# A change to a kernel

A Trainium2 kernel in Tile. Each change is traced through the code before it is run; then its result is given, and at the end why.

## The reference

~~~python
import numpy as np
import jax
import jax.numpy as jnp
def _softmax(x, axis=-1):
    return jax.nn.softmax(x, axis=axis)
def _gelu(x):
    return jax.nn.gelu(x, approximate=True)
def _silu(x):
    return jax.nn.silu(x)
def _sigmoid(x):
    return jax.nn.sigmoid(x)
def _layernorm(x, axis=-1, eps=1e-5):
    m = jnp.mean(x, axis=axis, keepdims=True)
    v = jnp.var(x, axis=axis, keepdims=True)
    return (x - m) / jnp.sqrt(v + eps)
def _scatter_add(tgt, idx, src, axis=0):
    return tgt.at[idx].add(src)
def _segment_sum(src, seg, n):
    return jax.ops.segment_sum(src, seg, n)
kernel_name = 'mk_adj_resnorm_d1_adj_256_13a3ee'
def setup_inputs(seed: int = 0):
    np.random.seed(seed)
    _w = jnp.asarray
    def _rec_inputs():
        import jax
        import jax.numpy as jnp
        _gk = jax.random.key(seed)
        x = 7.22e-05 + 1 * jax.random.normal(jax.random.fold_in(_gk, 1), (8, 4096, 256), jnp.float32)
        _w = (1.0 + jnp.arange(4096, dtype=jnp.float32)) ** -0.5
        _w = _w / _w.mean()
        _pij = jnp.clip(0.00195312 * _w[:, None] * _w[None, :], 0.0, 1.0)
        _a = jax.random.uniform(jax.random.fold_in(_gk, 2), (4096, 4096)) < _pij
        _a = jnp.logical_or(_a, jnp.swapaxes(_a, -1, -2))
        _a = jnp.logical_or(_a, jnp.eye(4096, dtype=bool))
        _af = _a.astype(jnp.float32)
        _af = _af * jax.random.uniform(jax.random.fold_in(_gk, 3), (4096, 4096), jnp.float32, 0.05, 0.119748)
        adj = _af
        return x, adj
    x, adj = _rec_inputs()
    def _L0_gnn_setup():
        import jax, jax.numpy as jnp
        import numpy as np
        B, N, F_IN, F_OUT = (8, 4096, 256, 256)
        key = jax.random.key(seed)
        k1, k2, k3 = jax.random.split(key, 3)
        H = jax.random.normal(k1, (B, N, F_IN), dtype=jnp.float32)
        W = jax.random.normal(k2, (F_IN, F_OUT), dtype=jnp.float32) * (1.0 / np.sqrt(F_IN))
        A = jax.random.normal(k3, (N, N), dtype=jnp.float32) * (1.414 * np.sqrt(2.0 / (N + N)))
        return {'H': H, 'W': W, 'A': A}
    _L0_gnn_all = _L0_gnn_setup()
    _L0_gnn_in = {k: v for k, v in _L0_gnn_all.items() if k in ('W', )}
    del _L0_gnn_all
    return {
        "x": x,
        "adj": adj,
        "L0_gnn_W": _L0_gnn_in["W"],
    }
def reference(x, adj, L0_gnn_W):
    import jax
    import jax.numpy as jnp
    def _L0_gnn_ref(H, W, A):
        import jax, jax.numpy as jnp
        import numpy as np
        B, N, F_IN, F_OUT = (8, 4096, 256, 256)
        HW = jnp.einsum('bnf,fo->bno', H, W)
        A_norm = jax.nn.relu((A + A.T) * 0.5)
        D = jnp.sum(A_norm, axis=1)
        D_safe = jnp.where(D > 0, D, 1.0)
        d_inv_sqrt = jnp.where(D > 0, D_safe ** (-0.5), 0.0)
        DAD = d_inv_sqrt[:, None] * A_norm * d_inv_sqrt[None, :]
        L_norm = jnp.eye(N, dtype=H.dtype) - DAD
        out = jnp.einsum('nm,bmo->bno', L_norm, HW)
        return jax.nn.relu(out)
    x = _layernorm(x + _L0_gnn_ref(x, L0_gnn_W, adj), axis=-1)
    return x
~~~

## The kernel

This version passes the check below.

~~~python
from contextlib import ExitStack, nullcontext
from itertools import chain
import concourse.bass as bass
import concourse.tile as tile
from concourse import mybir
from concourse.masks import make_identity
from concourse._compat import with_exitstack
F32 = mybir.dt.float32
AF = mybir.ActivationFunctionType
ALU = mybir.AluOpType
AX = mybir.AxisListType
BF16 = mybir.dt.bfloat16
I32 = mybir.dt.int32
U32 = mybir.dt.uint32
KINDS = [3, 1, 2, 4, 8, 12, 5, 10, 9, 6, 0]
ONE = slice(1, 5)
OFFERS = [
    (0, (1, 4), (3, 12)),
    (0, (2, 8), (3, 12)),
    (1, (1, 2), (5, 10)),
    (1, (4, 8), (5, 10)),
    (2, (1, 2), (9, 6)),
    (2, (4,), (6,)),
    (2, (8,), (9,)),
]
SEQ = [1, 2, 3, 4, 5, 6, 7, 0, *range(8, 16)]
HUB = {0, 1, 3, 6, *range(8, 15)}
CAPS = [
    [2, 3, 3, 3, 2, 1, 2, 1, 2, 1, 6],
    [1, 3, 3, 3, 2, 1, 1, 1, 2, 1, 4],
    [1, 3, 3, 2, 2, 1, 2, 2, 1, 1, 3],
    [1, 3, 3, 3, 2, 1, 1, 1, 1, 1, 2],
    [1, 3, 3, 2, 2, 2, 1, 1, 1, 1, 2],
    [1, 3, 3, 2, 2, 1, 1, 1, 1, 1, 2],
    [1, 3, 3, 2, 2, 1, 1, 1, 1, 1, 1],
    [1, 3, 3, 2, 2, 1, 1, 1, 1, 0, 2],
    [1, 1, 2, 2, 2, 1, 1, 1, 2, 1, 1],
    [1, 2, 2, 2, 2, 1, 1, 1, 1, 1, 1],
    [1, 2, 2, 2, 2, 1, 1, 1, 1, 1, 1],
    [1, 2, 2, 2, 2, 0, 1, 1, 1, 1, 1],
    [1, 2, 2, 2, 2, 1, 1, 1, 1, 0, 1],
    [1, 2, 2, 2, 2, 1, 1, 1, 1, 0, 1],
    [1, 1, 2, 2, 2, 1, 1, 1, 1, 0, 1],
    [0, 4, 4, 0, 0, 0, 0, 0, 0, 0, 1],
]
@with_exitstack
def kernel_body(
    ctx: ExitStack,
    tc: tile.TileContext,
    x: bass.AP,
    adj: bass.AP,
    w: bass.AP,
    out: bass.AP,
):
    nc = tc.nc
    B, N, F = x.shape
    FO = w.shape[1]
    P = 128
    S = 512
    A = S // P
    NS = N // S
    NB = N // P
    FC = F // P
    G = B * FO
    NU = NB // 2
    Q = 64
    QU = 4
    HOLD = 10
    RING = 12
    EPS = 1e-5
    NK = len(KINDS)
    tiles = [sum(caps) for caps in CAPS]
    first = [[sum(caps[:k]) for k in range(NK)] for caps in CAPS]
    mid = KINDS.index(4), KINDS.index(5)
    tmax = max(tiles)
    const = ctx.enter_context(tc.tile_pool(name="const", bufs=1))
    dram = ctx.enter_context(tc.tile_pool(name="dram", bufs=1, space=bass.MemoryType.DRAM))
    ident = const.tile([P, P], F32, name="ident")
    make_identity(nc, ident)
    w_sb = const.tile([P, FC, FO], F32, name="w_sb")
    nc.scalar.dma_start(w_sb, w.rearrange("(c p) o -> p c o", p=P))
    part = const.tile([P, NB, N // Q], F32, name="part")
    neg_half = const.tile([P, NB], F32, name="neg_half")
    nc.vector.memset(neg_half, -0.5)
    e = const.tile([P, NB], F32, name="e")
    r = const.tile([P, NB], F32, name="r")
    minus_r = const.tile([P, NB], F32, name="minus_r")
    a_dram = dram.tile([N + 1, N], F32, name="a_dram")
    g_dram = dram.tile([N + 1, G], F32, name="g_dram")
    zero = const.tile([NB, P], F32, name="zero")
    nc.vector.memset(zero, 0.0)
    nc.scalar.dma_start(a_dram[N : N + 1, :].rearrange("o (k q) -> (o k) q", q=P), zero)
    nc.scalar.dma_start(g_dram[N : N + 1, :].rearrange("o (k q) -> (o k) q", q=P), zero[: G // P])
    psum = ctx.enter_context(tc.tile_pool(name="psum", bufs=4, space=bass.MemoryType.PSUM))
    ipool = ctx.enter_context(tc.tile_pool(name="ipool", bufs=2))
    lists = {}
    lower = const.tile([P, P], BF16, name="lower")
    ones = const.tile([P, P], BF16, name="ones")
    nc.vector.memset(ones, 1.0)
    nc.gpsimd.affine_select(
        lower, ones, pattern=[[1, P]], compare_op=ALU.is_gt, fill=0.0, base=0, channel_multiplier=-1
    )
    iota_q = const.tile([P, P], F32, name="iota_q")
    nc.gpsimd.iota(
        iota_q, pattern=[[1, P]], base=0, channel_multiplier=0, allow_small_or_imprecise_dtypes=True
    )
    iota_p = const.tile([P, 1], F32, name="iota_p")
    nc.gpsimd.iota(
        iota_p, pattern=[[0, 1]], base=0, channel_multiplier=1, allow_small_or_imprecise_dtypes=True
    )
    jval = const.tile([P, NB], F32, name="jval")
    nc.gpsimd.iota(
        jval, pattern=[[1, NB]], base=-NB, channel_multiplier=0, allow_small_or_imprecise_dtypes=True
    )
    carry = const.tile([P, NK, NB], F32, name="carry")
    nc.vector.memset(carry, 1.0)
    nc.vector.memset(carry[:, :, 0:1], 0.0)
    kinds = const.tile([P, NK], F32, name="kinds")
    limit = const.tile([P, NU, NK], F32, name="limit")
    base = const.tile([P, NU, NK], F32, name="base")
    for k in range(NK):
        nc.gpsimd.memset(kinds[:, k : k + 1], float(KINDS[k] or -1))
        for u in range(NU):
            nc.gpsimd.memset(limit[:, u, k : k + 1], float(CAPS[u][k] * P))
            nc.gpsimd.memset(base[:, u, k : k + 1], float(first[u][k] * P + 1))
    own = const.tile([P, QU, 2], F32, name="own")
    nc.vector.memset(own, 0.0)
    for s in range(QU):
        h = slice((s % 2) * Q, (s % 2 + 1) * Q)
        nc.vector.memset(own[h, s, s // 2 : s // 2 + 1], 1.0)
    over = const.tile([P, NU], F32, name="over")
    def blocks(u):
        return min(2, NB - 1 - 2 * u)
    plan = {}
    def scan(tot, low, n, name):
        incl = ipool.tile([P, n], F32, tag=f"incl{n}", name=f"incl_{name}", bufs=1)
        nc.vector.tensor_tensor_scan(
            incl, carry.rearrange("p k m -> p (k m)")[:, :n], tot, 0.0, ALU.mult, ALU.add
        )
        pos = ipool.tile([P, n], F32, tag=f"pos{n}", name=f"pos_{name}", bufs=1)
        nc.vector.tensor_sub(pos, incl, tot)
        nc.vector.tensor_add(pos, pos, low)
        return pos, incl
    def patterns(u):
        used = ipool.tile([P, QU, NB], F32, tag="used", name=f"used_{u}", bufs=1)
        nb = blocks(u)
        if nb == 1:
            nc.vector.memset(used, 0.0)
        lo = (2 * u + 1) * 2
        nc.vector.tensor_scalar(
            used[:, : 2 * nb],
            part[:, :, lo : lo + 2 * nb].rearrange("p m s -> p s m"),
            0.0,
            None,
            ALU.is_gt,
        )
        diag = used[:, :, 2 * u + 1 : 2 * u + 1 + nb]
        nc.vector.tensor_tensor(diag, diag, own[:, :, :nb], ALU.max)
        two = ipool.tile([P, 2, NB], F32, tag="two", name=f"two_{u}", bufs=1)
        uv = used.rearrange("p (b h) m -> p b h m", b=2)
        nc.vector.scalar_tensor_tensor(two, uv[:, :, 1], 2.0, uv[:, :, 0], ALU.mult, ALU.add)
        pat = ipool.tile([P, NB], F32, tag="pat", name=f"pat_{u}")
        nc.vector.scalar_tensor_tensor(pat, two[:, 1], 4.0, two[:, 0], ALU.mult, ALU.add)
        if u in HUB:
            nc.vector.memset(pat[:, :1], 0.0)
        kind = ipool.tile([P, NK, NB], BF16, tag="kind", name=f"kind_{u}")
        nc.vector.tensor_tensor(
            kind,
            pat.unsqueeze(1).to_broadcast([P, NK, NB]),
            kinds.unsqueeze(2).to_broadcast([P, NK, NB]),
            ALU.is_equal,
        )
        plan[u] = pat, kind
    def count(u, tot, low):
        kind = plan[u][1].rearrange("p k m -> p (k m)")
        nc.tensor.matmul(tot, lhsT=ones, rhs=kind, start=True, stop=True)
        nc.tensor.matmul(low, lhsT=lower, rhs=kind, start=True, stop=True)
    def at_once(*kinds):
        at = [KINDS.index(k) for k in kinds]
        return slice(at[0], at[-1] + 1, at[-1] - at[0] or 1)
    def place(u, tot, low):
        pat, kind = plan[u]
        pos, incl = scan(tot, low, NK * NB, f"k{u}")
        yield
        pos = pos.rearrange("p (k m) -> p k m", k=NK)
        n = ONE.stop - ONE.start
        total = ipool.tile([P, NK], F32, tag="total", name=f"total_{u}", bufs=1)
        nc.vector.tensor_copy(total, incl.rearrange("p (k m) -> p k m", k=NK)[:, :, NB - 1])
        free = ipool.tile([P, NK], F32, tag="free", name=f"free_{u}", bufs=1)
        nc.vector.tensor_tensor(free, total, limit[:, u], ALU.min)
        nc.vector.tensor_add(free, free, base[:, u])
        nc.vector.tensor_tensor(total, total, limit[:, u], ALU.max)
        ends = ipool.tile([P, NK], F32, tag="ends", name=f"ends_{u}", bufs=1)
        nc.vector.tensor_add(ends, base[:, u], limit[:, u])
        upto = ipool.tile([P, 4, n], F32, tag="upto", name=f"upto_{u}", bufs=1)
        nc.vector.tensor_copy(upto[:, 0], limit[:, u, ONE])
        off = ipool.tile([P, 4, n], F32, tag="off", name=f"off_{u}", bufs=1)
        nc.vector.tensor_copy(off[:, 0], base[:, u, ONE])
        for s, ones_, twos in OFFERS:
            k, t = at_once(*ones_), at_once(*twos)
            c = slice(k.start - ONE.start, k.stop - ONE.start, k.step)
            nc.vector.tensor_sub(off[:, s + 1, c], free[:, t], upto[:, s, c])
            nc.vector.tensor_sub(upto[:, s + 1, c], ends[:, t], off[:, s + 1, c])
            nc.vector.tensor_tensor(upto[:, s + 1, c], upto[:, s + 1, c], total[:, k], ALU.min)
            nc.vector.tensor_add(free[:, t], upto[:, s + 1, c], off[:, s + 1, c])
        upper = ipool.tile([P, NK], F32, tag="upper", name=f"upper_{u}", bufs=1)
        nc.vector.tensor_copy(upper, limit[:, u])
        nc.vector.tensor_copy(upper[:, ONE], upto[:, 3])
        fits = ipool.tile([P, NK, NB], F32, tag="fits", name=f"fits_{u}", bufs=1)
        nc.vector.tensor_tensor(
            fits, pos, upper.unsqueeze(2).to_broadcast([P, NK, NB]), ALU.is_lt
        )
        step = ipool.tile([P, 3, n], F32, tag="step", name=f"step_{u}", bufs=1)
        nc.vector.tensor_sub(step, off[:, 1:], off[:, :3])
        way = ipool.tile([P, n, NB], F32, tag="way", name=f"way_{u}", bufs=1)
        for s in range(3):
            more = way if s == 0 else ipool.tile([P, QU, NB], F32, tag="used", name=f"more_{u}_{s}", bufs=1)
            nc.vector.tensor_tensor(
                more, pos[:, ONE], upto[:, s].unsqueeze(2).to_broadcast([P, n, NB]), ALU.is_ge
            )
            nc.vector.tensor_tensor(
                more, more, step[:, s].unsqueeze(2).to_broadcast([P, n, NB]), ALU.mult
            )
            if s > 0:
                nc.vector.tensor_add(way, way, more)
        nc.vector.tensor_add(pos[:, ONE], pos[:, ONE], way)
        nc.vector.tensor_tensor(fits, fits, kind, ALU.mult)
        nc.vector.tensor_tensor(
            pos, pos, base[:, u].unsqueeze(2).to_broadcast([P, NK, NB]), ALU.add
        )
        nc.vector.tensor_tensor(pos, pos, fits, ALU.mult)
        slot = ipool.tile([P, NB], F32, tag="slot", name=f"slot_{u}", bufs=4)
        nc.vector.tensor_reduce(slot, pos.rearrange("p k m -> p m k"), AX.X, ALU.add)
        none = ipool.tile([P, NB], F32, tag="none", name=f"none_{u}", bufs=1)
        nc.vector.tensor_scalar(none, slot, 0.0, None, ALU.is_equal)
        rest = ipool.tile([P, NB], BF16, tag="rest", name=f"rest_{u}", bufs=4)
        nc.vector.scalar_tensor_tensor(rest, pat, 0.0, none, ALU.is_gt, ALU.mult)
        plan[u] = slot, rest
    def count_rest(u, tot, low):
        rest = plan[u][1]
        nc.tensor.matmul(tot, lhsT=ones, rhs=rest, start=True, stop=True)
        nc.tensor.matmul(low, lhsT=lower, rhs=rest, start=True, stop=True)
    def place_rest(u, tot, low):
        slot, rest = plan[u]
        pos, incl = scan(tot, low, NB, f"r{u}")
        yield
        room = CAPS[u][KINDS.index(0)] * P
        nc.vector.tensor_scalar(over[:, u : u + 1], incl[:, NB - 1 : NB], float(room), None, ALU.is_gt)
        fits = ipool.tile([P, NB], F32, tag="fits1", name=f"fits1_{u}", bufs=1)
        nc.vector.scalar_tensor_tensor(fits, pos, float(room), rest, ALU.is_lt, ALU.mult)
        nc.vector.scalar_tensor_tensor(
            pos, pos, float(first[u][KINDS.index(0)] * P + 1), fits, ALU.add, ALU.mult
        )
        nc.vector.tensor_add(slot, slot, pos)
        ip = ipool.tile([P, NB], I32, tag="ip", name=f"ip_{u}", bufs=1)
        nc.vector.tensor_scalar(ip, slot, -1.0, None, ALU.add)
        digit = ipool.tile([P, NB], I32, tag="digit", name=f"digit_{u}", bufs=1)
        at = ipool.tile([P, 2, NB], F32, tag="at", name=f"at_{u}", bufs=4)
        nc.vector.tensor_single_scalar(digit, ip, 7, ALU.arith_shift_right)
        nc.vector.tensor_copy(at[:, 0], digit)
        nc.vector.tensor_single_scalar(digit, ip, P - 1, ALU.bitwise_and)
        nc.vector.tensor_copy(at[:, 1], digit)
        plan[u] = at
    def spread(u, hot, inn, val):
        at, t = plan[u], tiles[u]
        plan[u] = hot, val
        for m in range(0, NB, NB // 4):
            ms = slice(m, m + NB // 4)
            nc.vector.tensor_tensor(
                hot[:, ms],
                iota_q.unsqueeze(1).to_broadcast([P, NB // 4, P]),
                at[:, 1, ms].unsqueeze(2).to_broadcast([P, NB // 4, P]),
                ALU.is_equal,
            )
            yield
        nc.vector.tensor_tensor(
            inn[:, :, :t],
            iota_q[:, :t].unsqueeze(1).to_broadcast([P, NB, t]),
            at[:, 0, :].unsqueeze(2).to_broadcast([P, NB, t]),
            ALU.is_equal,
        )
        nc.vector.tensor_tensor(
            val[:, :, 0, :t], inn[:, :, :t], jval.unsqueeze(2).to_broadcast([P, NB, t]), ALU.mult
        )
        nc.vector.tensor_scalar(val[:, :, 1, :t], inn[:, :, :t], iota_p, None, ALU.mult)
    def collect(u, pl):
        hot, val = plan[u]
        for m in range(NB):
            nc.tensor.matmul(
                pl,
                lhsT=hot[:, m, :],
                rhs=val[:, m, :, : tiles[u]],
                start=(m == 0),
                stop=(m == NB - 1),
            )
    def index(u, pl):
        t = tiles[u]
        low = ipool.tile([P, tmax], F32, tag="low", name=f"low_{u}")
        nc.vector.tensor_copy(low[:, :t], pl[:, 1, :])
        nc.vector.scalar_tensor_tensor(low[:, :t], pl[:, 0, :], float(P), low[:, :t], ALU.mult, ALU.add)
        gi = ipool.tile([P, tmax], U32, tag="gi", name=f"gi_{u}", bufs=3)
        nc.vector.tensor_scalar(gi[:, :t], low[:, :t], float(N), None, ALU.add)
        ai = ipool.tile([P, tmax], U32, tag="ai", name=f"ai_{u}", bufs=3)
        m0, m1 = first[u][mid[0]], first[u][mid[1]]
        if blocks(u) == 1:
            m0 = m1 = t
        for ts, n, k in (
            (slice(0, m0), NB, 2 * u + 1),
            (slice(m0, m1), NB, 2 * u + 2),
            (slice(m1, t), NU, u),
        ):
            if ts.start == ts.stop:
                continue
            nc.vector.tensor_scalar(
                ai[:, ts], low[:, ts], float(n), float(N * n + k), ALU.mult, ALU.add
            )
        plan[u] = gi, ai
        yield
    def run(steps):
        for _ in steps:
            pass
    blocks_pool = ctx.enter_context(tc.tile_pool(name="adj", bufs=4))
    with (
        tc.tile_pool(name="sym", bufs=3) as spool,
        tc.tile_pool(name="xin", bufs=2) as xpool,
        tc.tile_pool(name="stat1", bufs=2) as stat1,
        ExitStack() as holds,
    ):
        hpool = {
            m: holds.enter_context(tc.tile_pool(name=f"hold_{m}", bufs=1)) for m in range(NB - HOLD, NB)
        }
        strips = holds.enter_context(tc.tile_pool(name="strips", bufs=10))
        def load_adj(i, j):
            t = blocks_pool.tile([P, A, S], F32, tag="adj", name=f"adj_{i}_{j}")
            nc.sync.dma_start(
                t,
                adj[i * S : (i + 1) * S, j * S : (j + 1) * S].rearrange("(a p) s -> p a s", p=P),
            )
            return t
        def symmetrise(i, j, tij, tji, sym):
            for a in range(A):
                pt = psum.tile([P, S], F32, tag="b0", name=f"tr_{i}_{j}_{a}")
                for c in range(A):
                    ins = nc.tensor.transpose(
                        pt[:, c * P : (c + 1) * P], tji[:, c, a * P : (a + 1) * P], ident
                    )
                done_pe.append(ins.ins)
                nc.vector.tensor_add(sym[:, a, :], pt, tij[:, a, :])
                yield
        def keep(i, j, sym, diag):
            nc.scalar.activation(sym, sym, AF.Relu, scale=0.5)
            nc.vector.tensor_reduce(
                part[:, i * A : (i + 1) * A, j * S // Q : (j + 1) * S // Q],
                sym.rearrange("p a (c q) -> p a c q", q=Q),
                AX.X,
                ALU.add,
            )
            nc.scalar.dma_start(
                a_dram[i * S : (i + 1) * S, j * S : (j + 1) * S].rearrange("(a p) s -> p a s", p=P), sym
            )
            if i == j:
                for a in range(A):
                    nc.gpsimd.tensor_copy(diag[:, a, :], sym[:, a, a * P : (a + 1) * P])
        def degrees(i):
            ms = slice(i * A, (i + 1) * A)
            deg = stat1.tile([P, A], F32, tag="deg", name=f"deg_{i}")
            none = stat1.tile([P, A], F32, tag="none", name=f"none_{i}")
            nc.vector.tensor_reduce(deg, part[:, ms, :], AX.X, ALU.add)
            nc.vector.tensor_scalar(none, deg, 0.0, None, ALU.is_le)
            nc.vector.tensor_add(e[:, ms], deg, none)
            nc.gpsimd.tensor_tensor(r[:, ms], e[:, ms], neg_half[:, :A], ALU.pow)
            nc.vector.tensor_scalar(minus_r[:, ms], r[:, ms], -1.0, None, ALU.mult)
        def lower_diagonal(i, diag):
            ms = slice(i * A, (i + 1) * A)
            minus_e = stat1.tile([P, A], F32, tag="minus_e", name=f"minus_e_{i}")
            nc.vector.tensor_scalar(minus_e, e[:, ms], -1.0, None, ALU.mult)
            for a in range(A):
                m = i * A + a
                nc.vector.scalar_tensor_tensor(
                    diag[:, a, :], ident, minus_e[:, a : a + 1], diag[:, a, :], ALU.mult, ALU.add
                )
                nc.gpsimd.dma_start(
                    a_dram[m * P : (m + 1) * P, m * P : (m + 1) * P], diag[:, a, :]
                )
        held = {}
        lead = [psum.tile([P, S], F32, tag="b1", name=f"lead_{c}") for c in range(G // S)]
        done = []
        done_pe = []
        waiting = []
        loads = []
        def load(t, source):
            with tc.issue_after(loads[-1]) if loads else nullcontext():
                loads.append(nc.gpsimd.dma_start(t, source).ins)
        def fetch(m):
            t = strips.tile([P, P], F32, tag="strip", name=f"strip_{m}")
            load(t, a_dram[m * P : (m + 1) * P, :P])
            return t
        def multiply(m, g, strip):
            for c in range(G // S):
                nc.tensor.matmul(
                    lead[c],
                    lhsT=strip,
                    rhs=g[:, c * S : (c + 1) * S],
                    start=not done,
                    stop=len(done) == NB - 1,
                    skip_group_check=True,
                )
                yield
            done.append(m)
        def form(m, known, alone=False):
            H = B // 2
            xin = []
            for h in range(2):
                t = xpool.tile([P, H, F], F32, tag="xin", name=f"xin_{m}_{h}", bufs=3)
                source = x[h * H : (h + 1) * H, m * P : (m + 1) * P, :].rearrange("b p f -> p b f")
                if alone:
                    load(t, source)
                else:
                    nc.sync.dma_start(t, source)
                xin.append(t)
            xt = xpool.tile([P, B, FC, P], F32, tag="xt", name=f"xt_{m}", bufs=1)
            for b in range(0, B, 2):
                pt = psum.tile([P, 2, FC, P], F32, tag="b0", name=f"xtr_{m}_{b}")
                for k in range(2):
                    for c in range(FC):
                        nc.tensor.transpose(pt[:, k, c, :], xin[b // H][:, b % H + k, c * P : (c + 1) * P], ident)
                nc.scalar.copy(xt[:, b : b + 2], pt)
                yield
            if known:
                g = xpool.tile([P, G], F32, tag="g", name=f"gt_{m}")
            else:
                g = hpool[m].tile([P, G], F32, name=f"held_{m}")
            for b in range(0, B, 2):
                pg = psum.tile([P, 2 * FO], F32, tag="b0", name=f"pg_{m}_{b}")
                for k in range(2):
                    for c in range(FC):
                        ins = nc.tensor.matmul(
                            pg[:, k * FO : (k + 1) * FO],
                            lhsT=xt[:, b + k, c, :],
                            rhs=w_sb[:, c, :],
                            start=(c == 0),
                            stop=(c == FC - 1),
                        )
                done_pe.append(ins.ins)
                to = g[:, b * FO : (b + 2) * FO]
                if known:
                    nc.scalar.mul(to, pg, r[:, m : m + 1])
                else:
                    nc.scalar.copy(to, pg)
                yield
            if known:
                nc.scalar.dma_start(g_dram[m * P : (m + 1) * P, :], g)
                waiting.append((m, g, fetch(m)))
            else:
                held[m] = g
        def release(m):
            g = held.pop(m)
            if m % 2:
                nc.vector.tensor_scalar(g, g, r[:, m : m + 1], None, ALU.mult)
            else:
                nc.scalar.mul(g, g, r[:, m : m + 1])
            nc.scalar.dma_start(g_dram[m * P : (m + 1) * P, :], g)
            waiting.append((m, g, fetch(m)))
        diags = {}
        def release_all(i):
            for m in range(i * A, (i + 1) * A):
                if m in held:
                    release(m)
            lower_diagonal(i, diags.pop(i))
        known, early = [], list(range(NB - HOLD, NB))
        credit = 0.0
        due = []
        def run_due(flush=False):
            for d in due:
                d[0] -= 1
            while due and (flush or due[0][0] <= 0):
                _, fn, args = due.pop(0)
                fn(*args)
        def count_place(u):
            tot = psum.tile([P, NK * NB], F32, tag="b0", name=f"tot_{u}")
            low = psum.tile([P, NK * NB], F32, tag="b0", name=f"low_{u}")
            count(u, tot, low)
            run(place(u, tot, low))
        def count_place_rest(u):
            pr = psum.tile([P, 2, NB], F32, tag="b0", name=f"pr_{u}")
            count_rest(u, pr[:, 0], pr[:, 1])
            run(place_rest(u, pr[:, 0], pr[:, 1]))
        def collect_index(u):
            pl = psum.tile([P, 2, tiles[u]], F32, tag="b0", name=f"pl_{u}")
            collect(u, pl)
            run(index(u, pl))
        def spread_early(u):
            hot = spool.tile([P, A, S], F32, tag="sym", name=f"hot_{u}")
            mixed = blocks_pool.tile([P, A, S], F32, tag="adj", name=f"mixed_{u}")
            mixed = mixed.rearrange("p a s -> p (a s)")
            n = NB * tmax
            return spread(
                u,
                hot.rearrange("p a s -> p (a s)").bitcast(BF16).rearrange("p (m q) -> p m q", q=P),
                mixed[:, :n].rearrange("p (m t) -> p m t", t=tmax),
                mixed[:, n : 2 * n].bitcast(BF16).rearrange("p (m k t) -> p m k t", k=2, t=tmax),
            )
        for i in range(NS):
            diag = stat1.tile([P, A, P], F32, tag="diag", name=f"diag_{i}")
            for j in range(i, NS):
                tij = load_adj(i, j)
                tji = load_adj(j, i) if j > i else tij
                parts = [(i, j, tij, tji)] + ([(j, i, tji, tij)] if j > i else [])
                parts = [(p, spool.tile([P, A, S], F32, tag="sym", name=f"sym_{p[0]}_{p[1]}")) for p in parts]
                credit += (1.0 if j > i else 0.5) * (1 if i < 4 else 2)
                beside = [multiply(*args) for args in waiting]
                waiting.clear()
                products = len(beside)
                some = i < NS - 2 or i == j
                while some and credit >= 1.0 and (known or early):
                    beside.append(form(known.pop(0), True, i >= 4) if known else form(early.pop(0), False))
                    credit -= 1.0
                    some = i < NS - 2
                credit = min(credit, 1.0)
                for p, sym in parts:
                    for _ in symmetrise(*p, sym):
                        pass
                if i == NS - 1:
                    release_all(i - 1)
                    beside = beside[products:] + beside[:products]
                for n, b in enumerate(beside):
                    with tc.issue_after(done_pe[-1]) if i == NS - 1 and n < 2 else nullcontext():
                        for _ in b:
                            pass
                for (rows, cols, _, _), sym in parts:
                    keep(rows, cols, sym, diag)
                run_due()
            degrees(i)
            diags[i] = diag
            if i != NS - 2:
                release_all(i)
            known += range(i * A, min((i + 1) * A, NB - HOLD))
            if i == 1:
                for n, u in enumerate(SEQ[:2]):
                    patterns(u)
                    due += [[2 + n, count_place, (u,)], [4 + n, count_place_rest, (u,)]]
                due.sort(key=lambda d: d[0])
            elif i == 2:
                for n, u in enumerate(SEQ[2:4]):
                    patterns(u)
                    due.append([1 + n, count_place, (u,)])
                due.append([3, count_place_rest, (SEQ[2],)])
            elif i < 5 and i > 2:
                pieces = spread_early(SEQ[i - 3])
                for n in range(5):
                    due.append([1 + n // 2, next, (pieces, None)])
                due.append([4, collect_index, (SEQ[i - 3],)])
        run_due(True)
        for m in known:
            for _ in form(m, True):
                pass
        for args in sorted(waiting, key=lambda args: args[0] >= NB - HOLD):
            for _ in multiply(*args):
                pass
    def residual(i, engine):
        xr = blocks_pool.tile([P, B, F], F32, tag="adj", name=f"xr_{i}")
        engine.dma_start(xr, x[:, i * P : (i + 1) * P, :].rearrange("b p f -> p b f"))
        return xr
    def evict(i, py, ypool):
        y = ypool.tile([P, B, FO], F32, tag="y", name=f"y_{i}", bufs=1)
        for c in range(G // S):
            nc.scalar.activation(
                y.rearrange("p b o -> p (b o)")[:, c * S : (c + 1) * S],
                py[c],
                AF.Relu,
                scale=minus_r[:, i : i + 1],
            )
        return y
    def moments(i, y, z, stat):
        nc.vector.tensor_add(z, z, y)
        return statistics(i, z, stat)
    def statistics(i, z, stat, tag=""):
        n = z.shape[1]
        stats = stat.tile([P, n, 6], F32, tag=f"stats{n}", name=f"stats_{i}{tag}")
        mv = stat.tile([P, n, 2], F32, tag=f"mv{n}", name=f"mv_{i}{tag}")
        rstd = stat.tile([P, n], F32, tag=f"rstd{n}", name=f"rstd_{i}{tag}")
        for b in range(n):
            nc.vector.bn_stats(stats[:, b, :], z[:, b, :])
        for b in range(n):
            nc.vector.bn_aggr(mv[:, b, :], stats[:, b, :])
        nc.vector.tensor_scalar(rstd, mv[:, :, 1], EPS, None, ALU.add)
        return mv, rstd
    def inverse_root(i, v, stat):
        n = v.shape[1]
        half = stat.tile([P, n], F32, tag="half", name=f"half_{i}")
        bits = stat.tile([P, n], I32, tag="bits", name=f"bits_{i}")
        root = stat.tile([P, n], F32, tag="root", name=f"root_{i}")
        nc.vector.tensor_single_scalar(bits, v.bitcast(I32), 1, ALU.arith_shift_right)
        nc.vector.tensor_copy(half, bits)
        nc.vector.tensor_scalar(root.bitcast(I32), half, -1.0, float(0x5F3759DF), ALU.mult, ALU.add)
        for _ in range(3):
            nc.vector.tensor_mul(half, root, root)
            nc.vector.scalar_tensor_tensor(half, half, -0.5, v, ALU.mult, ALU.mult)
            nc.vector.scalar_tensor_tensor(root, half, 1.5, root, ALU.add, ALU.mult)
        return root
    def normalise(i, z, mv, rstd):
        for b in range(B):
            nc.vector.tensor_scalar(
                z[:, b, :],
                z[:, b, :],
                mv[:, b, 0:1],
                rstd[:, b : b + 1],
                ALU.subtract,
                ALU.mult,
            )
        nc.sync.dma_start(out[:, i * P : (i + 1) * P, :].rearrange("b p f -> p b f"), z)
    a_rows = a_dram.rearrange("j (c q) -> (j c) q", q=P)
    a_pairs = a_dram.rearrange("j (c q) -> (j c) q", q=2 * P)
    def targets(u, kind):
        if kind == 0:
            kind = 15 if blocks(u) == 2 else 3
        out = []
        for b in range(2):
            h = kind >> 2 * b & 3
            if h:
                out.append((b, {1: slice(0, Q), 2: slice(Q, P), 3: slice(0, P)}[h]))
        return out
    def steps_of(u):
        of = {k: list(range(f, f + c)) for k, f, c in zip(KINDS, first[u], CAPS[u])}
        groups = []
        for one, two in ((1, 2), (0, None), (3, None), (6, None), (9, None), (5, 10), (12, None), (4, 8)):
            a, b = of[one], of.get(two, [])
            groups.append(
                [[(k, ts[n]) for k, ts in ((one, a), (two, b)) if n < len(ts)] for n in range(max(len(a), len(b)))]
            )
        few, all_rows = groups[:2]
        all_rows += [[(0, -1)]] * (u in HUB)
        if len(all_rows) < 4:
            return few + all_rows + list(chain.from_iterable(groups[2:]))
        mixed = [s for n in range(max(len(few), len(all_rows))) for s in few[n : n + 1] + all_rows[n : n + 1]]
        return mixed + list(chain.from_iterable(groups[2:]))
    with (
        tc.tile_pool(name="ypool", bufs=2) as ypool,
        tc.tile_pool(name="rows", bufs=RING + 2) as apool,
        ExitStack() as gath,
    ):
        ring = [
            gath.enter_context(tc.tile_pool(name=f"gath_{k}", bufs=1)).tile([P, G], F32, name=f"g{k}")
            for k in range(RING)
        ]
        hub = gath.enter_context(tc.tile_pool(name="hub", bufs=1)).tile([P, G], F32, name="g_hub")
        hub_loads = []
        ring_tiles = []
        lpool = gath.enter_context(tc.tile_pool(name="spread", bufs=1))
        stat = gath.enter_context(tc.tile_pool(name="stat", bufs=3))
        steps = [(u, step) for u in SEQ for step in steps_of(u)]
        order = [(u, k, t) for u, step in steps for k, t in step]
        got = {}
        engines = {
            "pe": mybir.EngineType.PE,
            "act": mybir.EngineType.Activation,
            "dve": mybir.EngineType.DVE,
            "pool": mybir.EngineType.Pool,
        }
        def queue(engine):
            traced = reversed(nc.cur_bb.bb.instructions)
            return tc.issue_after(next(i for i in traced if i.engine == engines[engine]))
        def gather(n):
            if n >= len(order):
                return
            u, kind, t = order[n]
            both = len(targets(u, kind)) == 2
            at = apool.tile([P, 2 * P], F32, tag="a", name=f"ga_{u}_{t % tmax}")
            if t < 0:
                if not hub_loads:
                    with queue("pool"):
                        hub_loads.append(nc.gpsimd.dma_start(hub, g_dram[:P, :]))
                with queue("pool"):
                    nc.gpsimd.dma_start(at, a_dram[:P, (2 * u + 1) * P : (2 * u + 3) * P])
                got[u, t] = (at, hub)
                return
            gi, ai = plan[u]
            with queue("pool"):
                nc.gpsimd.indirect_dma_start(
                    out=at if both else at[:, :P],
                    out_offset=None,
                    in_=a_pairs if both else a_rows,
                    in_offset=bass.IndirectOffsetOnAxis(ap=ai[:, t : t + 1], axis=0),
                    element_offset=P if both else 0,
                )
            n = len(ring_tiles)
            gt = ring[n % RING]
            ring_tiles.append(gt)
            with queue("pool"):
                nc.gpsimd.indirect_dma_start(
                    out=gt,
                    out_offset=None,
                    in_=g_dram,
                    in_offset=bass.IndirectOffsetOnAxis(ap=gi[:, t : t + 1], axis=0),
                    bounds_check=N if n < RING else N - 1,
                    oob_is_err=False,
                )
            got[u, t] = (at, gt)
        later = []
        def after(n, fn, *args):
            later.append((n, fn, args))
        def run_later(by):
            ready = [l for l in later if l[0] <= by]
            later[:] = [(n - by, fn, args) for n, fn, args in later if n > by]
            for _, fn, args in ready:
                fn(*args)
        u = SEQ[0]
        xr = {i: residual(i, nc.sync) for i in (0, *range(2 * u + 1, 2 * u + 1 + blocks(u)))}
        for n in range(RING):
            gather(n)
        n = RING
        py = {0: lead}
        left = {}
        def finish_last(i):
            z, banks = xr.pop(i), py.pop(i)
            y = ypool.tile([P, B, FO], F32, tag="y", name=f"y_{i}", bufs=1)
            n = S // FO
            parts = [slice(c * n, (c + 1) * n) for c in range(G // S)]
            for c, bs in enumerate(parts):
                with queue("act"):
                    nc.scalar.activation(
                        y[:, bs].rearrange("p b o -> p (b o)"),
                        banks[c],
                        AF.Relu,
                        scale=minus_r[:, i : i + 1],
                    )
            with queue("pool"):
                nc.gpsimd.tensor_add(z[:, parts[0]], z[:, parts[0]], y[:, parts[0]])
            with queue("dve"):
                nc.vector.tensor_add(z[:, parts[1]], z[:, parts[1]], y[:, parts[1]])
            stats = []
            for c in range(len(parts) + 1):
                if c < len(parts):
                    if c == 2:
                        with queue("dve"):
                            nc.vector.tensor_add(z[:, parts[3]], z[:, parts[3]], y[:, parts[3]])
                    with queue("dve"):
                        mv, rstd = statistics(i, z[:, parts[c]], stat, f"_{c}")
                    if c == 0:
                        with queue("pool"):
                            nc.gpsimd.tensor_add(z[:, parts[2]], z[:, parts[2]], y[:, parts[2]])
                    with queue("pool"):
                        nc.gpsimd.tensor_tensor(rstd, rstd, neg_half[:, :n], ALU.pow)
                    stats.append((mv, rstd))
                if c == 0:
                    continue
                bs, (mv, rstd) = parts[c - 1], stats[c - 1]
                shift = stat.tile([P, n], F32, tag="shift", name=f"shift_{c - 1}")
                with queue("dve"):
                    nc.vector.scalar_tensor_tensor(shift, mv[:, :, 0], -1.0, rstd, ALU.mult, ALU.mult)
                for b in range(n):
                    nc.scalar.activation(
                        y[:, bs.start + b, :],
                        z[:, bs.start + b, :],
                        AF.Identity,
                        bias=shift[:, b : b + 1],
                        scale=rstd[:, b : b + 1],
                    )
                nc.sync.dma_start(out[bs, i * P : (i + 1) * P, :].rearrange("b p f -> p b f"), y[:, bs])
        def finish(i):
            if i == NB - 1:
                finish_last(i)
                return
            with queue("act"):
                y = evict(i, py.pop(i), ypool)
            def rest():
                z = xr.pop(i)
                with queue("dve"):
                    mv, var = moments(i, y, z, stat)
                with queue("dve"):
                    rstd = inverse_root(i, var, stat)
                def end():
                    in_turn(normalise, i, z, mv, rstd)
                after(3, end)
            after(1, rest)
        def residuals(rows):
            for i in rows:
                with queue("act"):
                    xr[i] = residual(i, nc.scalar)
        ahead = {u: {k: SEQ[n + k] for k in (2, 3, 4) if n + k < NU} for n, u in enumerate(SEQ)}
        def prepare(u):
            if 2 in ahead[u]:
                v = ahead[u][2]
                in_turn(
                    run,
                    spread(
                        v,
                        lpool.tile([P, NB, P], BF16, tag="hot", name=f"hot_{v}", bufs=1),
                        lpool.tile([P, NB, tmax], F32, tag="inn", name=f"inn_{v}", bufs=1),
                        lpool.tile([P, NB, 2, tmax], BF16, tag="val", name=f"val_{v}", bufs=1),
                    ),
                )
            if 4 in ahead[u]:
                in_turn(patterns, ahead[u][4])
        def lists(u):
            one = psum.tile([P, S], F32, tag="b0", name=f"lists0_{u}")
            two = psum.tile([P, S], F32, tag="b0", name=f"lists1_{u}")
            w = NK * NB
            tot, low = one[:, :w], two[:, :w]
            pr = one[:, w : w + 2 * NB].rearrange("p (k m) -> p k m", k=2)
            reads = []
            with queue("pe"):
                if 4 in ahead[u]:
                    count(ahead[u][4], tot, low)
                if 3 in ahead[u]:
                    count_rest(ahead[u][3], pr[:, 0], pr[:, 1])
                if 2 in ahead[u]:
                    v = ahead[u][2]
                    pl = two[:, w : w + 2 * tiles[v]].rearrange("p (k t) -> p k t", k=2)
                    collect(v, pl)
                    reads.append(index(v, pl))
            if 3 in ahead[u]:
                reads.append(place_rest(ahead[u][3], pr[:, 0], pr[:, 1]))
            if 4 in ahead[u]:
                reads.append(place(ahead[u][4], tot, low))
            def read(last):
                for steps in reads:
                    in_turn(next, steps, None)
                if last:
                    for steps in reads:
                        in_turn(run, steps)
            after(1, read, False)
            after(6, read, True)
        def in_turn(fn, *args):
            with queue("dve"):
                fn(*args)
        finish(0)
        side = None
        for q, (u, step) in enumerate(steps):
            new = q == 0 or steps[q - 1][0] != u
            last = q + 1 == len(steps) or steps[q + 1][0] != u
            if new:
                after(6, prepare, u)
                if q > 0:
                    after(10 if u != SEQ[-1] else 4, residuals, range(2 * u + 1, 2 * u + 1 + blocks(u)))
                left = {}
                for v, st in steps[q:]:
                    if v == u:
                        for k, t in st:
                            for b, _ in targets(u, k):
                                left[b] = left.get(b, 0) + 1
                begun = set()
                for b in range(blocks(u)):
                    py[2 * u + 1 + b] = []
            work = [(b, rows, *got[u, t]) for m in range(2) for k, t in step for b, rows in targets(u, k)[m : m + 1]]
            if work[0][1] == side != slice(0, P):
                work.reverse()
            side = work[-1][1]
            for b in sorted({wk[0] for wk in work}):
                if not py[2 * u + 1 + b]:
                    py[2 * u + 1 + b] = [
                        psum.tile([P, S], F32, tag=f"b{b}", name=f"py_{u}_{b}_{c}") for c in range(G // S)
                    ]
            fresh = []
            for b, rows, at, gt in work:
                hs = {(b, h) for h in range(2) if rows.start <= h * Q < rows.stop}
                assert not hs & begun or hs <= begun
                fresh.append(not hs & begun)
                begun |= hs
                left[b] -= 1
            for c in range(G // S):
                for (b, rows, at, gt), new_rows in zip(work, fresh):
                    both = any(len(targets(u, k)) == 2 for k, t in step)
                    off = b * P if both else 0
                    n_rows = rows.stop - rows.start
                    by = P // 4 if n_rows == Q and u >= 8 else n_rows
                    for lo in range(rows.start, rows.stop, by):
                        with queue("pe"):
                            nc.tensor.matmul(
                                py[2 * u + 1 + b][c][lo : lo + by, :],
                                lhsT=at[:, off + lo : off + lo + by],
                                rhs=gt[:, c * S : (c + 1) * S],
                                start=new_rows,
                                stop=left[b] == 0,
                                skip_group_check=True,
                            )
            for k, t in step:
                gather(n)
                n += 1
            run_later(sum(1 + (rows == slice(0, P)) for _, rows, _, _ in work))
            for b in {wk[0] for wk in work}:
                if left[b] == 0:
                    finish(2 * u + 1 + b)
                    if b == 0:
                        after(2, lists, u)
        while later:
            run_later(1)
    anyf = ipool.tile([P, 1], F32, tag="anyf", name="anyf")
    nc.vector.tensor_reduce(anyf, over, AX.X, ALU.max)
    anyi = ipool.tile([P, 1], I32, tag="anyi", name="anyi")
    nc.vector.tensor_copy(anyi, anyf)
    short = nc.values_load(anyi[0:1, 0:1], min_val=0, max_val=1)
    with tc.If(short > 0):
        with (
            tc.tile_pool(name="full", bufs=3) as full,
            tc.tile_pool(name="ypool3", bufs=2) as ypool,
            tc.tile_pool(name="stat3", bufs=3) as stat,
        ):
            for i in range(NB):
                lt = full.tile([P, NB, P], F32, tag="l", name=f"l_{i}", bufs=2)
                nc.sync.dma_start(
                    lt, a_dram[:N, i * P : (i + 1) * P].rearrange("(m p) q -> p m q", p=P)
                )
                py = [psum.tile([P, S], F32, tag="b0", name=f"pz_{i}_{c}") for c in range(G // S)]
                for m in range(NB):
                    gt = full.tile([P, G], F32, tag="g", name=f"gf_{i}_{m}", bufs=4)
                    nc.sync.dma_start(gt, g_dram[m * P : (m + 1) * P, :])
                    for c in range(G // S):
                        nc.tensor.matmul(
                            py[c],
                            lhsT=lt[:, m, :],
                            rhs=gt[:, c * S : (c + 1) * S],
                            start=(m == 0),
                            stop=(m == NB - 1),
                        )
                y = evict(i, py, ypool)
                z = residual(i, nc.scalar)
                mv, var = moments(i, y, z, stat)
                normalise(i, z, mv, inverse_root(i, var, stat))
_INS = ["x", "adj", "L0_gnn_W"]
_OUTS = [((8, 4096, 256), "float32")]
def kernel(**inputs):
    import numpy as _np
    import concourse.bacc as _bacc
    import concourse.tile as _tile
    from concourse import mybir as _mybir
    from concourse.bass_utils import run_bass_kernel_spmd as _run
    nc = _bacc.Bacc("TRN2", target_bir_lowering=False, num_devices=1)
    arrays, args = {}, []
    for name in _INS:
        a = _np.ascontiguousarray(inputs[name])
        arrays[f"in_{name}_dram"] = a
        args.append(nc.dram_tensor(f"in_{name}_dram", a.shape, _mybir.dt.from_np(a.dtype), kind="ExternalInput").ap())
    for i, (shape, dtype) in enumerate(_OUTS):
        dt = _mybir.dt.from_np(_np.dtype(dtype))
        args.append(nc.dram_tensor(f"out_{i}_dram", shape, dt, kind="ExternalOutput").ap())
    with _tile.TileContext(nc) as tc:
        kernel_body(tc, *args)
    r = _run(nc, [arrays], core_ids=[0])
    got = tuple(r.results[0][f"out_{i}_dram"] for i in range(len(_OUTS)))
    return got[0]
~~~

## The check

Each version is built for the chip and then run in the instruction-level simulator with its race detector on. The run must end, and the outputs must be finite and agree with the reference within bounds. A version can fail by a data race, a semaphore race, a deadlock, NaN or inf, wrong values, a read of memory that it has not written, or a refusal by the build. The simulator fills memory that was never written with NaN and refuses most reads of bytes that still belong to an earlier tile. Tile gives a tile its slot at its first write; tiles of one tag take their slots in the order in which the code first writes them, while other ready work may be reordered; a deadlock over slots is found when the kernel is built.

## Change 1, to the kernel above

~~~diff
--- before.py
+++ after.py
@@ -67,6 +67,7 @@
     QU = 4
     HOLD = 10
     RING = 12
+    KP = 2
     EPS = 1e-5
     NK = len(KINDS)
     tiles = [sum(caps) for caps in CAPS]
@@ -858,20 +859,22 @@
                 fresh.append(not hs & begun)
                 begun |= hs
                 left[b] -= 1
+            few = all(rows.stop - rows.start < P for _, rows, _, _ in work)
+            nk = KP if few else 1
             for c in range(G // S):
-                for (b, rows, at, gt), new_rows in zip(work, fresh):
-                    both = any(len(targets(u, k)) == 2 for k, t in step)
-                    off = b * P if both else 0
-                    n_rows = rows.stop - rows.start
-                    by = P // 4 if n_rows == Q and u >= 8 else n_rows
-                    for lo in range(rows.start, rows.stop, by):
+                for kp in range(nk):
+                    cc = (c + kp * (G // S) // nk) % (G // S)
+                    ps = slice(kp * P // nk, (kp + 1) * P // nk)
+                    for (b, rows, at, gt), new_rows in zip(work, fresh):
+                        both = any(len(targets(u, k)) == 2 for k, t in step)
+                        off = b * P if both else 0
                         with queue("pe"):
                             nc.tensor.matmul(
-                                py[2 * u + 1 + b][c][lo : lo + by, :],
-                                lhsT=at[:, off + lo : off + lo + by],
-                                rhs=gt[:, c * S : (c + 1) * S],
-                                start=new_rows,
-                                stop=left[b] == 0,
+                                py[2 * u + 1 + b][cc][rows, :],
+                                lhsT=at[ps, off + rows.start : off + rows.stop],
+                                rhs=gt[ps, cc * S : (cc + 1) * S],
+                                start=new_rows and c < (G // S) // nk,
+                                stop=left[b] == 0 and c >= (nk - 1) * (G // S) // nk,
                                 skip_group_check=True,
                             )
             for k, t in step:
~~~

### Trace

1. The diff, hunk by hunk.
- Hunk 1 adds `KP = 2`.
- Hunk 2 rewrites the gathered product. It adds `few` and `nk`, and removes the `by` split of the output rows into 32-partition pieces. It adds a loop `kp` that cuts the contraction partitions of `at` and `gt` into `ps`, and rotates the bank index `c` to `cc`. It also changes `start` and `stop`. Touched: PSUM tiles `py[2u+1+b][cc]` (tags `b0`, `b1`), SBUF `at` (tag `a`), `ring` and `hub`. No pool size, semaphore or DMA changes.

2. Constants: `G = 8 * 256 = 2048`, `S = 512`, `G // S = 4`. Each `py` tile is [128, 512] fp32, which is 2 KiB per partition, one bank. `Q = 64`.

3. When `few` is false, `nk = 1`, `cc = c`, `ps = 0:128`, `start = new_rows and c < 4 = new_rows`, and `stop = left[b] == 0`. This is the old matmul without the `by` split. A step with a 64-row target beside a full target would need a kind such as 7 or 13, and neither is in `KINDS`. The paired steps (1,2), (4,8) and (5,10) have only half targets. Such steps therefore hold full targets only, where `by` was already `n_rows = 128`. These steps issue the same instructions as before.

4. When `few` is true (kinds 1, 2, 4, 8, 5, 10, 6, 9), `nk = 2` and `cc = (c + 2*kp) % 4`. Precedence gives `kp*4//2`, and `(nk-1)*4//2 = 2` for `stop`.
- c=0: kp0 to bank 0 with ps 0:64; kp1 to bank 2 with ps 64:128. Start is `new_rows`.
- c=1: kp0 to bank 1 with ps 0:64; kp1 to bank 3 with ps 64:128. Start is `new_rows`.
- c=2: kp0 to bank 2 with ps 0:64; kp1 to bank 0 with ps 64:128. No start; stop if last.
- c=3: kp0 to bank 3 with ps 0:64; kp1 to bank 1 with ps 64:128. No start; stop if last.

Is the sum complete? Each bank receives both halves of K once. The first visit carries the start and the second carries the stop. `rhs=gt[ps, cc*S:(cc+1)*S]` uses the same `cc` as the output. The arithmetic is the old product in two halves.

5. Does a start clear another group's bits? The first step is u=1, `[(1,t),(2,t')]`, with work (b0, rows 0:64) and (b0, rows 64:128), both fresh. The Trainium skill, "PSUM — Partial Sum Buffer", states that a first matmul clears the bits of its bank only on the quadrants it writes. Rows 0:64 are quadrants 0 and 1, and rows 64:128 are quadrants 2 and 3, so the two groups are independent. The second visit, with no start, adds where the first set the bits. Removing `by` for u ≥ 8 writes the same two quadrants in one instruction. For u=15, `CAPS` gives four steps of (1,2) and then kind 0 mapped to 3, a full step with `fresh` false, which accumulates. The bits are consistent on every trip.

6. Are the operands legal? `lhsT=at[64:128, ...]` and `rhs=gt[64:128, ...]` both start at partition 64, and the output starts at partition 0 or 64. The Trainium skill, "TensorE: Matmul & The Clock Gate", states that the row tile follows the start partition of the operands and the column tile follows the output's start, at 0, 32, 64 or 96. Starts of 0 and 64 qualify. K=64, M=64 and N=512 fit one bank.

7. Are the bytes read written? The gathers write all 128 partitions of `at` (columns 0:128, or 0:256 when `both`), and the first `RING` gathers write all 128 partitions of each ring tile; later ones, with `bounds_check=N - 1` and `oob_is_err=False`, may skip rows, which keep their old bytes. The columns `off + rows.start : off + rows.stop` are the union of the old `lo` pieces. For paired (4,8), `both` is false, `off = 0`, and only columns below 128 are read. The set of bytes read is unchanged.

8. Now the neighbours on TensorE. The new `ps` makes kp0 row tile 0 and kp1 row tile 64. The same TensorE page says matmuls in distinct row groups run concurrently, starting within a few ns of each other, and start and end in program order. The PSUM page quotes that different row tiles may not access one bank at the same time and that software must synchronise them. It reports the collision error measured for two such writes into one bank and quadrant. Tile gives two TensorE instructions queue order only, and that order does not suffice across row tiles. `queue("pe")` is `issue_after`, a NoSync edge that carries no semaphore.

9. Do two row tiles write the same bank and quadrants? They do. In the first step of u=1, with `py[3]`:
- M1, M2: tile 0 into bank 0, rows 0:64 and 64:128.
- M3, M4: tile 64 into bank 2.
- M5, M6: tile 0 into bank 1.
- M7, M8: tile 64 into bank 3.
- M9, M10: tile 0 into bank 2.
- M11, M12: tile 64 into bank 0.
- M13 to M16: banks 3, then 1.

M3 (tile 64) and M9 (tile 0) both write bank 2, partitions 0:64, columns 0:512. M1 and M11 do the same on bank 0. Before the change every write to a bank had K=128 from partition 0, and this pairing did not exist.

10. Is the pair ordered indirectly? One possible chain runs M3 to M7 on the same row and column tile, then on to M9. M7 must follow M3 on that tile, but M9 sits on row tile 0. Its tie to M7 is start and end order only, and its own tile predecessor is M5, whose tie to M3 is likewise start and end order. In the concurrent model, M5 ends after M3 by program-order ends and M9 follows M5 on its tile, so a timing argument for separation exists. The Trainium skill does not give that chain as the synchronisation it demands. No wait on completion stands between M3 and M9 in the printed lines.

11. Across steps the pairs continue. The last matmuls of step one are tile 64 into bank 1. Step two opens with tile 0 into bank 0, whose last writer was tile 64 (M11, M12), then tile 64 into bank 2, whose last writer was tile 0. A wait on a gather may fall there, but it is a DMA wait and says nothing of the completion of the matmuls of the step just before. Nearly every `few` step repeats the pattern.

12. The remaining places are unchanged. `left`, `finish`, `gather`, `run_later` and the slot order of `b0` and `b1` are the same, since allocation still precedes the loop. The first writes of the `py` tiles in tag `b0` now run 0, 2, 1, 3 where a split step opens them, with four slots for these four tiles. Each waits on earlier evictions and, in `b0`, on VectorE's reads of the `lists` tiles, so no slot cycle forms.

13. Weighing. The values, the written bits, the operand legality and the reads all close. What stays open is that two TensorE writes from different row tiles go into one bank and quadrant pair with queue order alone between them, first at M3 and M9 of the first step of u=1, on every schedule. The rotation separates adjacent matmuls and leaves some chance of a pass through the chain in step 10. The forecast is a PSUM bank conflict reported as a data race.

Verdict before the run: it fails with a data race (chance of passing: 36 in 100).

### Result

The version failed with a data race.

~~~text
PsumBankConflict: PSUM bank conflict (core 0): PE WRITE(py_1_0_2_5260) and the earlier PE WRITE(py_1_0_2_5260) both use PSUM bank 5, partitions 0-31, and nothing orders them: the earlier instruction is PE instruction #2335 and engine PE is only synchronized with PE instructions through #2300. PSUM collision: two Tensor Engine matmuls from different row tiles (stationary operands at SBUF partitions 64 and 0, tiling mode 64x64) write the same PSUM bank quadrant (partitions 0-63 and 0-63) without ordering. The PE array runs different row tiles of one tiling mode concurrently; on trn2 this is NRT error 1004 (PSUM_COLLISION) at 4 or more fp32 columns per matmul and silently wrong sums at 1-2 columns.
Prior Instruction I-5264 :  PE Matmult out=[dt.float32@py_1_0_2_5260_set:[[512, 64], [1, 512]]] in=[dt.float32@g0_5112_set+132096:[[2048, 64], [1, 512]], dt.float32@ga_1_1_5173_set+16384:[[256, 64], [1, 64]]] start_tensor_calc=True stop_tensor_calc=False tile_size=(64, 64) tile_position=(64, 0) 
Current Instruction I-5270 :  PE Matmult out=[dt.float32@py_1_0_2_5260_set:[[512, 64], [1, 512]]] in=[dt.float32@g0_5112_set+1024:[[2048, 64], [1, 512]], dt.float32@ga_1_1_5173_set:[[256, 64], [1, 64]]] start_tensor_calc=False stop_tensor_calc=False tile_size=(64, 64) tile_position=(0, 0) 
~~~

## Trying a fix

Steps 8 to 10 already found this. The message's I-5264 is M3, partition 64, and I-5270 is M9, partition 0, on `py_1_0_2`, bank 5; PE is synchronized only through #2300, M3 is #2335. A completion wait must separate the visits, and step 11's pairs need the same row tile on both sides.

~~~diff
--- before.py
+++ after.py
@@ -828,4 +828,5 @@
         finish(0)
         side = None
+        turn = 0
         for q, (u, step) in enumerate(steps):
             new = q == 0 or steps[q - 1][0] != u
@@ -862,20 +863,28 @@
             few = all(rows.stop - rows.start < P for _, rows, _, _ in work)
             nk = KP if few else 1
-            for c in range(G // S):
-                for kp in range(nk):
-                    cc = (c + kp * (G // S) // nk) % (G // S)
+            banks = [c + d for c in range(G // S // nk) for d in range(0, G // S, G // S // nk)]
+            pairs = list(zip(work, fresh))
+            for phase in range(nk):
+                if phase:
+                    in_turn(nc.vector.tensor_copy, e[rows, 0:1], acc[:, 0:1])
+                    banks.reverse()
+                    pairs.reverse()
+                for cc in banks:
+                    kp = (cc * nk // (G // S) + phase + turn) % nk
                     ps = slice(kp * P // nk, (kp + 1) * P // nk)
-                    for (b, rows, at, gt), new_rows in zip(work, fresh):
+                    for (b, rows, at, gt), new_rows in pairs:
                         both = any(len(targets(u, k)) == 2 for k, t in step)
                         off = b * P if both else 0
+                        acc = py[2 * u + 1 + b][cc][rows, :]
                         with queue("pe"):
                             nc.tensor.matmul(
-                                py[2 * u + 1 + b][cc][rows, :],
+                                acc,
                                 lhsT=at[ps, off + rows.start : off + rows.stop],
                                 rhs=gt[ps, cc * S : (cc + 1) * S],
-                                start=new_rows and c < (G // S) // nk,
-                                stop=left[b] == 0 and c >= (nk - 1) * (G // S) // nk,
+                                start=new_rows and phase == 0,
+                                stop=left[b] == 0 and phase == nk - 1,
                                 skip_group_check=True,
                             )
+            turn = (turn + nk - 1) % KP
             for k, t in step:
                 gather(n)
~~~

Within a phase each bank has one row tile. VectorE reads the last output of phase 0, and phase 1 starts by writing that output, so its wait covers all of phase 0. `turn` lets the next split step begin with the row tiles that ended this one. Scratch `e` is dead by then and costs no space. Open risks are the read in mid-accumulation, the added VectorE ordering, and the mix with 128-row tiles. Chance of passing: 72 in 100.

The patched version passed the check.

The run confirms that no two row tiles of one tiling mode meet unordered in a bank quadrant for the simulator; it was not run on a chip. The patch cures the fault. VectorE's read makes phase 1 wait for all of phase 0, and `turn` keeps the row tiles across split steps. It gives up overlap between the two phases and the split's original bank rotation. Within a phase the two row tiles still write different banks with no wait between them. Step 11's pairs do not need the same row tile on both sides: a completion wait between the steps would serve as well. The wait and `turn` were not tested apart.

## Why change 1 failed

The rule comes from the message and from the Trainium skill, "PSUM — Partial Sum Buffer", which agree: different row tiles of one tiling mode may not write one bank quadrant at once, and software must synchronise them. `queue("pe")` gives a NoSync edge, which is queue order only. Earlier, every such write had K=128 from partition 0. An overlap on a chip gives error 1004, but five matmuls lie between this pair; whether they overlap was not tried on a chip.

The trace in hindsight. Step 11 is false for the step after the first one of u=1: kind 0 has four entries in `CAPS[1]` and `HUB` adds a fifth, so `steps_of` alternates and that second step is full, with `nk = 1` and K=128. The pair it describes arises where `few` steps are adjacent, as in u=15. Steps 8 and 9 decided it and hold. "Bank 2" in step 9 is the index `cc`, not the physical bank. Step 12 is false where it keeps the slot order because allocation precedes the loop: a tile gets its slot at its first write, and for tiles opened by a split step that order did change, to 0, 2, 1, 3. This did not bear on the failure. Step 10's doubt is settled for the checker: the chain through M5 and M7 counts as no ordering; for the chip it stays open. Step 11's cross-step pairs were not reached in the failing run. The patched version removes them, because `turn` carries across steps. It keeps the split in two halves, with the start on the first visit and the stop on the second, which supports steps 4 to 7 in the simulator.

To carry over. When a change lets matmuls of different row tiles of one tiling mode write one PSUM bank, as a split of the contraction into partition slices does, list for each bank and quadrant which row tiles write it, and look for a completion wait or an explicit drain between writes from different tiles of one mode. Rotating the banks and keeping queue order supplies no such wait.
